# A change to a kernel

A Trainium2 kernel in raw Bass. Each change is traced through the code before it is run; then its result is given, and at the end why.

## The inputs

From the reference program:

~~~python
kernel_name = 'mk_cond_resid_d4_seqx_r4_b38c88'
~~~

The reference program's inputs, by name, type and shape:

~~~text
x: float32 [128, 64, 256]
cond_1024: float32 [128, 256]
itok_BxS_2_50255: int32 [128, 64]
L0_cond_W_z: float32 [256, 256]
L0_cond_U_z: float32 [256, 256]
L0_cond_C_z: float32 [256, 256]
L0_cond_b_z: float32 [256]
L0_cond_W_r: float32 [256, 256]
L0_cond_U_r: float32 [256, 256]
L0_cond_C_r: float32 [256, 256]
L0_cond_b_r: float32 [256]
L0_cond_W: float32 [256, 256]
L0_cond_U: float32 [256, 256]
L0_cond_C: float32 [256, 256]
L0_cond_b: float32 [256]
L1_cond_time_maa_k: float32 [256]
L1_cond_time_maa_r: float32 [256]
L1_cond_w_recept: float32 [256, 256]
L1_cond_w_key: float32 [16, 256, 512]
L1_cond_w_value: float32 [16, 512, 256]
L2_cond_W: float32 [256, 512]
L2_cond_b: float32 [256]
L2_cond_alpha: float32 [256]
L3_cond_Wx: float32 [256, 256]
L3_cond_Wh: float32 [256, 256]
L3_cond_b: float32 [256]
~~~

## The kernel

This version passes the check below. Parts that the changes do not touch are left out, as marked.

~~~python
import numpy as np
from contextlib import ExitStack
import concourse.bass as bass
import concourse.mybir as mybir
F32 = mybir.dt.float32
F32R = mybir.dt.float32r
I32 = mybir.dt.int32
ALU = mybir.AluOpType
ACT = mybir.ActivationFunctionType
AX = mybir.AxisListType
P = 128
B, T, D = 128, 64, 256
K = D // P
W = K * B
NP = T // 2
E, F = 16, 512
C = B * T // E
FT = F // P
ST = C // P
NSLOT = E * C
# ... lines 21 to 36 stand in the diff
            return scope[0].enter_context(nc.sbuf_tensor(name, shape, dt))
        def sem(name):
            return ctx.enter_context(nc.semaphore(name))
        bank = [ctx.enter_context(nc.psum_tensor(f"bank{i}", [P, 512], F32)) for i in range(8)]
# ... lines 41 to 67 stand in the diff
            count = sb("count", [P, E * T])
            total, before = sb("total", [P, E]), sb("before", [P, E])
# ... lines 70 to 92 stand in the diff
            h3 = sb("h3", [P, 4, W])
            g2 = sb("g2", [P, W])
            gz, pre, hl = sb("gz", [P, W]), sb("pre", [P, W]), sb("hl", [P, W])
# ... lines 96 to 102 stand in the diff
        ws_hi, ws_lo = sem("ws_hi"), sem("ws_lo")
        x_hi, x_lo = sem("x_hi"), sem("x_lo")
        h_ready = sem("h_ready")
        proj_mm = [sem(f"proj_mm_{g}") for g in "rzh"]
        cond_in = [sem(f"cond_in_{g}") for g in "rzh"]
        r_mm, z_mm, c_mm = sem("r_mm"), sem("z_mm"), sem("c_mm")
        r_sig, z_sig, c_tanh = sem("r_sig"), sem("z_sig"), sem("c_tanh")
        rh_ready, wh_ready, ph_ready = sem("rh_ready"), sem("wh_ready"), sem("ph_ready")
        x1_ready, dx_ready, xk_ready = sem("x1_ready"), sem("dx_ready"), sem("xk_ready")
        tr_mm, row_ready, idx_ready = sem("tr_mm"), sem("row_ready"), sem("idx_ready")
        scat = [sem("scat0"), sem("scat1")]
        kv_in = [sem("kv_in0"), sem("kv_in1")]
        ein_in = [sem("ein_in0"), sem("ein_in1")]
        w_hi, w_lo = sem("w_hi"), sem("w_lo")
        einT_mm, ein_hi, ein_lo = sem("einT_mm"), sem("ein_hi"), sem("ein_lo")
        h_mm, rel_ready, sq_ready = sem("h_mm"), sem("rel_ready"), sem("sq_ready")
        hid_hi, hid_lo = sem("hid_hi"), sem("hid_lo")
        o_mm, o_ready = sem("o_mm"), sem("o_ready")
        y_out = [sem("y_out0"), sem("y_out1")]
        idy_ready = sem("idy_ready")
        gath = [sem(f"gath{i}") for i in range(4)]
        dx2_ready, xr_ready, xr_hi, xr_lo = sem("dx2_ready"), sem("xr_ready"), sem("xr_hi"), sem("xr_lo")
        rec_mm, rec_sig, yT_mm, ry_ready = sem("rec_mm"), sem("rec_sig"), sem("yT_mm"), sem("ry_ready")
        x2_ready, x2_hi, x2_lo = sem("x2_ready"), sem("x2_hi"), sem("x2_lo")
        x3_ready, x3_hi, x3_lo = sem("x3_ready"), sem("x3_hi"), sem("x3_lo")
        x2_used, x3_used = sem("x2_used"), sem("x3_used")
        h2_ready, h3_ready, hl_ready = sem("h2_ready"), sem("h3_ready"), sem("hl_ready")
# ... lines 130 to 135 stand in the diff
            return bass.ds(t * W + W, W)
        def pair(n, before=0):
            return bass.ds(n * 2 * W + (1 - before) * W, 2 * W)
        def half(k):
            return slice(k * B, (k + 1) * B)
        def split_of(tile):
            return lambda c, k: tile[:, c, :, k, :]
        block = ctx.enter_context(nc.Block())
        @block.sync
# ... lines 145 to 155 stand in the diff
            def load_rows(e, u):
                sp.dma_start(ein[:, u, :, :],
                             rows[bass.ds(e * C, C), :].rearrange("(s p) d -> p s d", p=P)).then_inc(ein_in[u], 16)
            def store(e, u):
                sp.wait_ge(o_ready, (e + 1) * 2)
                sp.dma_start(yrows[bass.ds(e * C, C), :].rearrange("(s p) d -> p s d", p=P),
                             yo[:, u, :, :]).then_inc(y_out[u], 16)
            load_kv(0, 0)
# ... lines 164 to 170 stand in the diff
                for u in range(2):
                    sp.wait_ge(w_lo, (2 * n + u - 1) * 2)
                    load_kv(2 * n + u, u)
                    sp.wait_ge(einT_mm, (2 * n + u - 1) * K)
# ... lines 175 to 178 left out
            with sp.Fori(0, NP) as n:
                sp.wait_ge(out_ready, n + 1)
                sp.dma_start(out[:, bass.ds(n * 2 * W, 2 * W)], xs[:, pair(n)]).then_inc(stored, 16)
            sp.wait_ge(stored, 16 * NP)
        @block.tensor
# ... lines 184 to 209 stand in the diff
                for k in range(K):
                    mm = pe.transpose(TR[:, k * P:(k + 1) * P], xk[:, half(k)], ident[:, :])
                mm.then_inc(tr_mm, 1)
            def pair_a(n, q):
                xn = split_of(xsp[:, 1 - q, :, :, :, :])
# ... lines 215 to 240 stand in the diff
                prod_split(gates[g][0], m, split_of(xsp[:, 0, :, :, :, :])).then_inc(proj_mm[g], 1)
            pe.wait_ge(um_in, 16)
            pe.wait_ge(v_ready, 3)
            pair_a(0, 0)
            pair_a(1, 1)
            with pe.Fori(1, NP // 2 - 1) as i:
                pair_a(2 * i, 0)
                pair_a(2 * i + 1, 1)
# ... lines 249 to 254 stand in the diff
                wait_past(pe, ein_lo, e * K)
                for k in range(K):
                    for s in range(ST):
                        mm = pe.transpose(TT[k][:, s * P:(s + 1) * P], ein[:, u, s, k * P:(k + 1) * P], ident[:, :])
                    mm.then_inc(einT_mm, 1)
            def hidden(e, u):
                pe.wait_ge(ein_lo, (e + 1) * K)
                pe.wait_ge(w_lo, e * 2 + 1)
                for f in range(FT):
                    wait_past(pe, rel_ready, e * FT + f - 1)
                    for k in range(K):
                        for a, b in ((HI, HI), (HI, LO), (LO, HI)):
                            mm = pe.matmul(HB[f % 2][:, :], wkr[:, u, a, k, f * P:(f + 1) * P], einr[:, b, k, :],
                                           start=k == 0 and (a, b) == (HI, HI), stop=k == K - 1 and a == LO)
                    mm.then_inc(h_mm, 1)
            def project(e, u):
                pe.wait_ge(w_lo, (e + 1) * 2)
                wait_past(pe, o_ready, (e - 1) * 2)
                for f in range(FT):
                    pe.wait_ge(hid_lo, e * FT + f + 1)
                    for s in range(ST):
                        for a, b in ((HI, HI), (HI, LO), (LO, HI)):
                            mm = pe.matmul(OB[2 * u + s // 2][:, (s % 2) * D:(s % 2 + 1) * D],
                                           hidr[:, a, f, s * P:(s + 1) * P], wvr[:, u, b, f, :],
                                           start=f == 0 and s % 2 == 0 and (a, b) == (HI, HI),
                                           stop=f == FT - 1 and a == LO, skip_group_check=True)
                mm.then_inc(o_mm, 1)
            def experts(i, last=False):
                for u in range(2):
                    hidden(2 * i + u, u)
# ... lines 285 to 300 stand in the diff
                    pe.wait_ge(gath[2 * q + s], count * 16)
                    for k in range(K):
                        mm = pe.transpose(Y[q][:, s * W + k * B:s * W + (k + 1) * B],
                                          yrow[:, 2 * q + s, k * P:(k + 1) * P], ident[:, :])
                mm.then_inc(yT_mm, 1)
            def proj2(n, q):
                pe.wait_ge(x2_lo, n + 1)
                prod_split(G[q], S_L2, split_of(x2s)).then_inc(x2_used, 1)
            def proj3(n, q):
                pe.wait_ge(x3_lo, n + 1)
# ... lines 311 to 320 stand in the diff
                if exists(n + 1):
                    proj2(n + 1, 1 - q)
# ... lines 323 to 325 left out
                    step3(2 * n - 3, q, 1)
                if exists(n):
# ... lines 328 to 334 stand in the diff
            pe.wait_ge(o_ready, E * 2)
            for n in range(-AHEAD, 4):
                pair_c(n, n % 2, n // 2)
            with pe.Fori(2, NP // 2 - 2) as i:
                pair_c(2 * i, 0, i)
                pair_c(2 * i + 1, 1, i)
            for n in range(NP - AHEAD, NP + 2):
                pair_c(n, n % 2, n // 2)
        @block.scalar
# ... lines 344 to 359 stand in the diff
                act.activation(wr[:, m, HI, :, :], wsrc[:, m, :, :], ACT.Copy).then_inc(ws_hi, 1)
            def split_x(n, q):
                own_wait()
                act.wait_ge(x_in, (n + 1) * 16)
                wait_past(act, proj_mm[2], n - 1)
                act.activation(xsp[:, q, HI, :, :, :].rearrange("p s k b -> p (s k b)"),
                               xs[:, pair(n)], ACT.Copy).then_inc(x_hi, 1)
            def row_out(t, u, sent):
                act.wait_ge(tr_mm, t + 1)
                wait_past(act, scat[u], sent * 16)
                act.activation(row[:, u, :], TR[:, 0:D], ACT.Copy).then_inc(row_ready, 1)
            def pair_a(n, q):
                for s in range(2):
                    t = 2 * n + s
                    for g, (dst, f, mm, done) in enumerate(((rg, ACT.Sigmoid, r_mm, r_sig),
                                                            (zg, ACT.Sigmoid, z_mm, z_sig),
# ... lines 376 to 387 stand in the diff
            pair_a(0, 0)
            pair_a(1, 1)
            with act.Fori(1, NP // 2 - 1) as i:
                pair_a(2 * i, 0)
                pair_a(2 * i + 1, 1)
            act.wait_ge(wrest_in, 32)
            split_matrix(3)
            pair_a(NP - 2, 0)
            split_matrix(4)
# ... lines 397 to 402 stand in the diff
                    act.wait_ge(einT_mm, e * K + k + 1)
                    if k == 0:
                        wait_past(act, h_mm, e * FT)
                    act.activation(einr[:, HI, k, :], TT[k][:, :], ACT.Copy).then_inc(ein_hi, 1)
            def expert(e, u, sent, last=False):
                for f in range(FT):
                    act.wait_ge(h_mm, e * FT + f + 1)
                    wait_past(act, sq_ready, e * FT + f - 1)
# ... lines 411 to 415 left out
                for j in range(2):
                    act.activation(yo[:, u, 2 * j:2 * j + 2, :].rearrange("p s d -> p (s d)"),
                                   OB[2 * u + j][:, :], ACT.Copy).then_inc(o_ready, 1)
# ... lines 419 to 421 left out
            with act.Fori(1, E // 2 - 1) as i:
                expert(2 * i, 0, i)
# ... lines 424 to 439 stand in the diff
                wait_past(act, x2_used, n)
                act.activation(flat(x2s, HI), xs[:, pair(n)], ACT.Copy).then_inc(x2_hi, 1)
            def high_x3(n):
                own_wait()
                act.wait_ge(x3_ready, 2 * n + 2)
                wait_past(act, x3_used, n)
                act.activation(flat(x3s, HI), xs[:, pair(n)], ACT.Copy).then_inc(x3_hi, 1)
# ... lines 447 to 462 left out
            def pair_c(n, q):
# ... lines 464 to 467 left out
                if exists(n - 2):
# ... lines 469 to 475 stand in the diff
                if exists(n):
                    gate2(2 * n + 1, q, 1)
                if exists(n + 2):
# ... lines 479 to 485 stand in the diff
            with act.Fori(2, NP // 2 - 2) as i:
                pair_c(2 * i, 0)
                pair_c(2 * i + 1, 1)
            for n in range(NP - AHEAD, NP + 2):
                pair_c(n, n % 2)
        @block.vector
        def _(dve):
            gates = [bank[0:2], bank[2:4], bank[4:6]]
# ... lines 494 to 499 stand in the diff
                dve.wait_ge(ws_hi, m + 1)
                low(wr[:, m, LO, :, :], wsrc[:, m, :, :], wr[:, m, HI, :, :], ws_lo)
            def low_x(n, q):
# ... lines 503 to 508 stand in the diff
            dve.wait_ge(c_in, 32)
            for g, v in enumerate((V_BR, V_BZ, V_BH)):
                dve.wait_ge(v_mm, g + 1)
                for k in range(K):
                    a = dve.tensor_scalar(v2[:, g, k, :, :],
                                          gates[g][1][:, half(k)].unsqueeze(1).broadcast_to([P, 2, B]),
                                          vec[:, v, k:k + 1], None, ALU.add)
                a.then_inc(v_ready, 1)
            dve.wait_ge(v_ready, 3)
            def add_cond(g, n, q):
                dve.wait_ge(proj_mm[g], n + 1)
                bk = gates[g][q]
# ... lines 521 to 525 left out
            def mix(t, u):
                dve.wait_ge(dx_ready, t + 1)
                wait_past(dve, tr_mm, t)
                for k in range(K):
                    a = dve.scalar_tensor_tensor(xk[:, half(k)], dx[:, u, half(k)], vec[:, V_MK, k:k + 1],
                                                 xs[:, bass.ds(t * W + W + k * B, B)], ALU.mult, ALU.add)
                a.then_inc(xk_ready, 1)
            def pair_a(n, q):
                for s in range(2):
                    t = 2 * n + s
# ... lines 536 to 555 stand in the diff
                        else:
                            add_cond(1, n + 1, 1 - q)
# ... lines 558 to 597 stand in the diff
            pair_a(1, 1)
            with dve.Fori(1, NP // 2 - 1) as i:
# ... lines 600 to 602 left out
            pair_a(NP - 2, 0)
            low_matrix(4)
# ... lines 605 to 610 stand in the diff
                    dve.wait_ge(ein_hi, e * K + k + 1)
                    low(einr[:, LO, k, :], TT[k][:, :], einr[:, HI, k, :], ein_lo)
            def expert(e, last=False):
                for f in range(FT):
# ... lines 615 to 621 stand in the diff
                    dve.wait_ge(hid_hi, e * FT + f + 1)
                    low(hidr[:, LO, f, :], sq, hidr[:, HI, f, :], hid_lo)
                if not last:
# ... lines 625 to 629 left out
            expert(E - 1, last=True)
            Y = bank[6:8]
            dve.wait_ge(y_out[0], 16 * (E // 2))
# ... lines 633 to 652 stand in the diff
                dve.tensor_tensor(rr[:, q, :], Y[q][:, :], rr[:, q, :], ALU.mult).then_inc(ry_ready, 1)
            def low_x2(n):
                dve.wait_ge(x2_hi, n + 1)
                low(flat(x2s, LO), xs[:, pair(n)], flat(x2s, HI), x2_lo)
# ... lines 657 to 668 left out
            def add_h2(t, s):
                dve.wait_ge(h2_ready, t + 2)
                dve.tensor_tensor(xs[:, at(t)], xs[:, at(t)], h2[:, s, :], ALU.add).then_inc(x3_ready, 1)
            def pair_c(n, q):
# ... lines 673 to 677 left out
                    gate_y(n + 2, q)
# ... lines 679 to 687 stand in the diff
                if exists(n + 2):
# ... lines 689 to 698 left out
            for n in range(NP - AHEAD, NP + 2):
                pair_c(n, n % 2)
        @block.gpsimd
# ... lines 702 to 712 stand in the diff
                               base=0, channel_multiplier=0).then_inc(consts, 1)
            pool.affine_select(lower[:, :], lower[:, :], pattern=[[1, P]], compare_op=ALU.is_gt, fill=0.0,
                               base=0, channel_multiplier=-1).then_inc(consts, 1)
            pool.affine_select(ident[:, :], ident[:, :], pattern=[[-1, P]], compare_op=ALU.not_equal, fill=1.0,
                               base=0, channel_multiplier=1).then_inc(consts, 1)
            last_slot, zero_row = pool.to_reg(NSLOT - 1), pool.to_reg(NSLOT)
            def step_a(t, u):
                own_wait()
# ... lines 721 to 743 left out
            with pool.Fori(2, NP) as n:
                step_a(2 * n, 0)
                scatter(2 * n - 1, 1, n - 1)
# ... lines 747 to 755 stand in the diff
                for j, wide in enumerate((wkr, wvr)):
                    part = [wide[:, u, c, :, :].rearrange("p a b -> p (a b)") for c in (HI, LO)]
                    pool.sem_inc(pool_paced, 1)
# ... lines 759 to 774 stand in the diff
                wait_past(pool, yT_mm, n - 1)
                pool.tensor_copy(idx[:, u:u + 1], slot_i[:, bass.ds(t, 1)]).then_inc(idy_ready, 1)
# ... lines 777 to 780 left out
            def add_y(n, q):
                pool.wait_ge(ry_ready, n + 1)
                if exists(n + 1):
                    pool.wait_ge(dx2_ready, n + 2)
                pool.sem_inc(pool_paced, 1)
                pool.tensor_tensor(xs[:, pair(n)], xs[:, pair(n)], rr[:, q, :], ALU.add).then_inc(x2_ready, 1)
            def add_h3(n, q):
                own_wait()
                pool.wait_ge(h3_ready, 2 * n + 3)
                pool.tensor_tensor(xs[:, pair(n)], xs[:, pair(n)],
# ... lines 791 to 797 stand in the diff
                if exists(n + 4):
# ... lines 799 to 802 left out
            pool.wait_ge(y_out[0], 16 * (E // 2))
            pool.wait_ge(y_out[1], 16 * (E // 2))
# ... lines 805 to 811 left out
def _halves(a):
    return a.reshape(K, P, -1).transpose(1, 0, 2)
def kernel(x, cond_1024, itok_BxS_2_50255, L0_cond_W_z, L0_cond_U_z, L0_cond_C_z, L0_cond_b_z, L0_cond_W_r,
           L0_cond_U_r, L0_cond_C_r, L0_cond_b_r, L0_cond_W, L0_cond_U, L0_cond_C, L0_cond_b,
           L1_cond_time_maa_k, L1_cond_time_maa_r, L1_cond_w_recept, L1_cond_w_key, L1_cond_w_value,
           L2_cond_W, L2_cond_b, L2_cond_alpha, L3_cond_Wx, L3_cond_Wh, L3_cond_b):
    import concourse.bacc as bacc
# ... lines 819 to 825 stand in the diff
    laid = {
# ... lines 827 to 832 stand in the diff
        "w_key": a(L1_cond_w_key).reshape(E, K, P, F).transpose(2, 0, 1, 3).reshape(P, E * K * F),
        "w_value": a(L1_cond_w_value).reshape(E, FT, P, D).transpose(2, 0, 1, 3).reshape(P, E * FT * D),
    }
    laid = {n: np.ascontiguousarray(v) for n, v in laid.items()}
# ... lines 837 to 839 left out
    rows = nc.dram_tensor("rows", (NSLOT, D), F32, kind="Internal").ap()
    yrows = nc.dram_tensor("yrows", (NSLOT + 1, D), F32, kind="Internal").ap()
# ... lines 842 to 845 left out
~~~

## The check

Each version is built for the chip and then run in the instruction-level simulator with its race detector on. The run must end, and the outputs must be finite and agree with the reference within bounds. A version can fail by a data race, a semaphore race, a deadlock, NaN or inf, wrong values, a read of memory that it has not written, or a refusal by the build. The simulator fills memory that was never written with NaN and refuses most reads of bytes that still belong to an earlier tile. The race detector takes semaphore waits and drains, with what follows from them, as order. Queue order serves between TensorE's matmuls and transposes, except in the row-tile case below; on another engine it does not order a compute instruction's write after an earlier compute instruction's read, whatever the distance. It also counts as data races, when nothing orders them, two engines on one PSUM bank and 32-partition quadrant, reads included; two matmuls from different row tiles of one tiling mode into one bank and quadrant; and two Pool instructions in which different Q7 cores both read or both write the same 16 partitions, the cores being counted from each operand's start partition. A wait on an engine's compute instruction covers its earlier compute instructions. Most reads of SBUF or PSUM bytes last written under another tensor's name are refused, padding included.

## Change 1, to the kernel above

~~~diff
--- before.py
+++ after.py
@@ -21,16 +21,18 @@
 HASH = 5099 % E
 NVEC = 8
 V_BZ, V_BR, V_BH, V_MK, V_MR, V_B2, V_AL, V_B3 = range(NVEC)
-C_R, C_Z, C_H, U_R, U_Z, U_H, L2_H, L3_H = range(8)
+C_R, C_Z, C_H = range(3)
+U_R, U_Z, U_H, L2_H, L3_H = range(5)
 S_R, S_Z, S_H, S_REC, S_L2, S_L3 = range(6)
 HI, LO = 0, 1
 AHEAD = 4
+EARLY = 2
 def wait_past(eng, sem, count):
     if not isinstance(count, int) or count > 0:
         eng.wait_ge(sem, count)
-def exists(m, end=NP):
-    return not isinstance(m, int) or 0 <= m < end
-def build(nc, x, cond, ids, mats, smats, vecs, w_key, w_value, out, rows, yrows):
+def exists(m, end=NP, start=0):
+    return not isinstance(m, int) or start <= m < end
+def build(nc, x, cond, ids, cmats, mats, smats, vecs, w_key, w_value, out, rows, yrows):
     with ExitStack() as ctx:
         scope = [ctx]
         def sb(name, shape, dt=F32):
@@ -41,27 +43,24 @@
         def pair_of(bk):
             return bk[:, :].rearrange("p (o s b) -> p o s b", o=K, s=2)
         xs = sb("xs", [P, (T + 1) * W])
-        wm = sb("wm", [P, 8, K, D])
+        wm = sb("wm", [P, 5, K, D])
         wr = sb("wr", [P, 6, 2, K, D], F32R)
         vec = sb("vec", [P, NVEC, K])
         leak = sb("leak", [P, K])
         leak_t = sb("leak_t", [P, W])
         ident = sb("ident", [P, P])
-        zeros = sb("zeros", [P, D])
         slot_i = sb("slot_i", [P, T], I32)
         idx = sb("idx", [P, 4], I32)
         wkv = sb("wkv", [P, 2, 2, K * F])
+        ein = sb("ein", [P, 2, ST, D])
+        rr = sb("rr", [P, 2, 2 * W])
+        dx2 = sb("dx2", [P, 2 * W])
+        xr = sb("xr", [P, 2 * W])
+        xrs = sb("xrs", [P, 2, 2, K, B], F32R)
         with ExitStack() as phase:
             scope[0] = phase
-            wsrc = sb("wsrc", [P, 6, K, D])
-            v2 = sb("v2", [P, 3, K, 2, B])
-            xsp = sb("xsp", [P, 2, 2, 2, K, B], F32R)
-            h = sb("h", [P, 2, W])
-            rg, zg, hh = sb("rg", [P, K, B]), sb("zg", [P, K, B]), sb("hh", [P, K, B])
-            rh, wh, ph = sb("rh", [P, W]), sb("wh", [P, W]), sb("ph", [P, W])
-            dx = sb("dx", [P, 2, W])
-            xk = sb("xk", [P, W])
-            row = sb("row", [P, 2, D])
+            wc = sb("wc", [P, 3, K, D])
+            zeros = sb("zeros", [P, D])
             onehot = sb("onehot", [P, E, T])
             eidx = sb("eidx", [P, E, T])
             carry = sb("carry", [P, E * T])
@@ -70,23 +69,33 @@
             lower = sb("lower", [P, P])
             id_i = sb("id_i", [P, T], I32)
             ef, pos, keep, slot_f = (sb(n, [P, T]) for n in ("ef", "pos", "keep", "slot_f"))
+        scope[0] = ctx
+        wkr = sb("wkr", [P, 2, 2, K, F], F32R)
+        wvr = sb("wvr", [P, 2, 2, FT, D], F32R)
         with ExitStack() as phase:
             scope[0] = phase
-            ein = sb("ein", [P, 2, ST, D])
+            wsrc = sb("wsrc", [P, 6, K, D])
+            v2 = sb("v2", [P, 3, K, 2, B])
+            xsp = sb("xsp", [P, 2, 2, 2, K, B], F32R)
+            h = sb("h", [P, 2, W])
+            rg = sb("rg", [P, K, B])
+            zg = sb("zg", [P, K, B])
+            hh = sb("hh", [P, K, B])
+            wh = sb("wh", [P, W])
+            dx = sb("dx", [P, 2, W])
+            xk = sb("xk", [P, W])
+            row = sb("row", [P, 2, D])
+            warm = sb("warm", [P, 1])
+        with ExitStack() as phase:
+            scope[0] = phase
             einr = sb("einr", [P, 2, K, C], F32R)
-            wkr = sb("wkr", [P, 2, 2, K, F], F32R)
-            wvr = sb("wvr", [P, 2, 2, FT, D], F32R)
             hrel = sb("hrel", [P, 2, C])
-            hsq = sb("hsq", [P, 2, C])
+            hsq = sb("hsq", [P, C])
             hidr = sb("hidr", [P, 2, FT, C], F32R)
             yo = sb("yo", [P, 2, ST, D])
         with ExitStack() as phase:
             scope[0] = phase
             yrow = sb("yrow", [P, 4, D])
-            rr = sb("rr", [P, 2, 2 * W])
-            dx2 = sb("dx2", [P, 2 * W])
-            xr = sb("xr", [P, 2 * W])
-            xrs = sb("xrs", [P, 2, 2, K, B], F32R)
             x2s = sb("x2s", [P, 2, 2, K, B], F32R)
             x3s = sb("x3s", [P, 2, 2, K, B], F32R)
             h2 = sb("h2", [P, 2, W])
@@ -96,7 +105,7 @@
         x_in, c_in, id_in = sem("x_in"), sem("c_in"), sem("id_in")
         cm_in, um_in, ws_in, wrest_in = sem("cm_in"), sem("um_in"), sem("ws_in"), sem("wrest_in")
         zfill, zeros_set = sem("zfill"), sem("zeros_set")
-        consts, const_step = sem("consts"), sem("const_step")
+        consts, const_step, warmed = sem("consts"), sem("const_step"), sem("warmed")
         route_step = sem("route_step")
         total_ready, before_mm, slots_ready = sem("total_ready"), sem("before_mm"), sem("slots_ready")
         v_mm, v_ready = sem("v_mm"), sem("v_ready")
@@ -130,6 +139,7 @@
         g_mm, g_sig, gz_ready, pre_ready = sem("g_mm"), sem("g_sig"), sem("gz_ready"), sem("pre_ready")
         p3_mm, out_ready, stored = sem("p3_mm"), sem("out_ready"), sem("stored")
         pool_paced = sem("pool_paced")
+        FIRST = 4
         ZPARTS = 4
         ZR = NSLOT // ZPARTS
         def at(t):
@@ -145,11 +155,22 @@
         def _(sp):
             sp.dma_start(xs[:, 0:W], cond).then_inc(c_in, 16)
             sp.dma_start(vec[:, :, :], vecs).then_inc(c_in, 16)
+            sp.dma_start(xs[:, pair(0)], x[:, 0:2 * W]).then_inc(x_in, 16)
             sp.dma_start(wsrc[:, 0:3, :, :], smats[:, 0:3, :, :]).then_inc(ws_in, 16)
-            sp.dma_start(xs[:, pair(0)], x[:, 0:2 * W]).then_inc(x_in, 16)
-            with sp.Fori(1, NP) as n:
+            sp.dma_start(wm[:, U_R:U_H + 1, :, :], mats[:, U_R:U_H + 1, :, :]).then_inc(um_in, 16)
+            for n in range(1, FIRST):
+                sp.wait_ge(x_in, n * 16)
+                sp.dma_start(xs[:, pair(n)], x[:, n * 2 * W:(n + 1) * 2 * W]).then_inc(x_in, 16)
+            sp.wait_ge(zeros_set, 1)
+            for i in range(ZPARTS):
+                sp.dma_start(rows[i * ZR:(i + 1) * ZR, :].rearrange("(p s) d -> p s d", p=P),
+                             zeros[:, :].unsqueeze(1).broadcast_to([P, ZR // P, D])).then_inc(zfill, 16)
+            sp.dma_start(yrows[NSLOT:NSLOT + 1, :], zeros[0:1, :]).then_inc(zfill, 16)
+            with sp.Fori(FIRST, NP) as n:
                 sp.wait_ge(x_in, n * 16)
                 sp.dma_start(xs[:, pair(n)], x[:, bass.ds(n * 2 * W, 2 * W)]).then_inc(x_in, 16)
+            sp.dma_start(wsrc[:, 3:6, :, :], smats[:, 3:6, :, :]).then_inc(wrest_in, 16)
+            sp.dma_start(wm[:, L2_H:L3_H + 1, :, :], mats[:, L2_H:L3_H + 1, :, :]).then_inc(wrest_in, 16)
             def load_kv(e, u):
                 sp.dma_start(wkv[:, u, 0, :], w_key[:, bass.ds(e * K * F, K * F)]).then_inc(kv_in[u], 16)
                 sp.dma_start(wkv[:, u, 1, :], w_value[:, bass.ds(e * FT * D, FT * D)]).then_inc(kv_in[u], 16)
@@ -164,7 +185,6 @@
             load_kv(1, 1)
             sp.wait_ge(scat[0], 16 * NP)
             sp.wait_ge(scat[1], 16 * NP)
-            sp.wait_ge(ws_lo, 6)
             load_rows(0, 0)
             load_rows(1, 1)
             with sp.Fori(1, E // 2) as n:
@@ -184,26 +204,27 @@
         def _(pe):
             gates = [bank[0:2], bank[2:4], bank[4:6]]
             MISC, TR = bank[6], bank[7]
-            def prod32(dst, m, rhs, start):
+            def prod32(dst, w, rhs, start):
                 for o in range(K):
                     for k in range(K):
-                        mm = pe.matmul(dst(o), wm[:, m, k, o * P:(o + 1) * P], rhs(k),
+                        mm = pe.matmul(dst(o), w[:, k, o * P:(o + 1) * P], rhs(k),
                                        start=start and o == 0 and k == 0, stop=k == K - 1, skip_group_check=True)
                 return mm
-            def prod_split(bk, m, rhs, halves=range(K)):
-                for o in halves:
-                    for k in range(K):
-                        for a, b in ((HI, HI), (HI, LO), (LO, HI)):
-                            mm = pe.matmul(pair_of(bk)[:, o, :, :], wr[:, m, a, k, o * P:(o + 1) * P], rhs(b, k),
-                                           start=o == 0 and k == 0 and (a, b) == (HI, HI),
-                                           stop=False, skip_group_check=True)
+            def prod_split(bk, m, rhs, first=0, last=6 * K):
+                passes = [(o, k, a, b) for o in range(K) for k in range(K) for a, b in ((HI, HI), (HI, LO), (LO, HI))]
+                for o, k, a, b in passes[first:last]:
+                    mm = pe.matmul(pair_of(bk)[:, o, :, :], wr[:, m, a, k, o * P:(o + 1) * P], rhs(b, k),
+                                   start=(o, k, a, b) == (0, 0, HI, HI), stop=False, skip_group_check=True)
                 return mm
             def step_of(bk, s):
                 return lambda o: pair_of(bk)[:, o, s, :]
             pe.wait_ge(c_in, 32)
             pe.wait_ge(cm_in, 16)
             for g, m in enumerate((C_R, C_Z, C_H)):
-                prod32(lambda o: gates[g][1][:, half(o)], m, lambda k: xs[:, half(k)], True).then_inc(v_mm, 1)
+                prod32(lambda o: gates[g][1][:, half(o)], wc[:, m, :, :], lambda k: xs[:, half(k)], True).then_inc(v_mm, 1)
+                if g == 0:
+                    pe.wait_ge(total_ready, 1)
+                    pe.matmul(MISC[:, 0:E], lower[:, :], total[:, :], start=True, stop=True).then_inc(before_mm, 1)
             def turn_rows(t):
                 pe.wait_ge(xk_ready, t + 1)
                 wait_past(pe, row_ready, t)
@@ -215,26 +236,27 @@
                 for s in range(2):
                     t = 2 * n + s
                     pe.wait_ge(h_ready, t + 1)
+                    more = exists(n + 1)
                     for g, (m, done) in enumerate(((U_R, r_mm), (U_Z, z_mm), (U_H, c_mm))):
                         if s == 0:
                             pe.wait_ge(cond_in[g], n + 1)
                         if g == 2:
+                            if more and s == 0:
+                                pe.wait_ge(x_lo, n + 2)
+                                prod_split(gates[0][1 - q], S_R, xn, 0, 4)
+                            if more and s == 1:
+                                prod_split(gates[1][1 - q], S_Z, xn, 6, 10)
                             pe.wait_ge(rh_ready, t + 1)
-                        rhs = (lambda k: rh[:, half(k)]) if g == 2 else (lambda k: h[:, s, half(k)])
-                        prod32(step_of(gates[g][q], s), m, rhs, False).then_inc(done, 1)
-                    if exists(n + 1):
-                        if s == 0:
-                            pe.wait_ge(x_lo, n + 2)
-                            prod_split(gates[0][1 - q], S_R, xn).then_inc(proj_mm[0], 1)
-                            prod_split(gates[1][1 - q], S_Z, xn, [0])
-                        else:
-                            prod_split(gates[1][1 - q], S_Z, xn, [1]).then_inc(proj_mm[1], 1)
-                            prod_split(gates[2][1 - q], S_H, xn).then_inc(proj_mm[2], 1)
-                    if exists(t - 1, T):
+                        rhs = (lambda k: rg[:, k, :]) if g == 2 else (lambda k: h[:, s, half(k)])
+                        prod32(step_of(gates[g][q], s), wm[:, m, :, :], rhs, False).then_inc(done, 1)
+                    if more and s == 0:
+                        prod_split(gates[0][1 - q], S_R, xn, 4).then_inc(proj_mm[0], 1)
+                        prod_split(gates[1][1 - q], S_Z, xn, 0, 6)
+                    if more and s == 1:
+                        prod_split(gates[1][1 - q], S_Z, xn, 10).then_inc(proj_mm[1], 1)
+                        prod_split(gates[2][1 - q], S_H, xn).then_inc(proj_mm[2], 1)
+                    if exists(t - 1, end=T):
                         turn_rows(t - 1)
-                    if isinstance(t, int) and t == 0:
-                        pe.wait_ge(total_ready, 1)
-                        pe.matmul(MISC[:, 0:E], lower[:, :], total[:, :], start=True, stop=True).then_inc(before_mm, 1)
             pe.wait_ge(x_lo, 1)
             for g, m in enumerate((S_R, S_Z, S_H)):
                 pe.wait_ge(ws_lo, g + 1)
@@ -249,6 +271,11 @@
             pair_a(NP - 2, 0)
             pair_a(NP - 1, 1)
             turn_rows(T - 1)
+            REC = bank[4]
+            def receptance(n):
+                pe.wait_ge(xr_lo, n + 1)
+                wait_past(pe, rec_sig, n)
+                prod_split(REC, S_REC, split_of(xrs)).then_inc(rec_mm, 1)
             TT, HB, OB = bank[0:2], bank[2:4], bank[4:8]
             def turn_in(e, u, n):
                 pe.wait_ge(ein_in[u], (n + 1) * 16)
@@ -285,16 +312,15 @@
                     if not (last and u):
                         turn_in(2 * i + u + 1, 1 - u, i + u)
                     project(2 * i + u, u)
+            for n in range(EARLY):
+                receptance(n)
             turn_in(0, 0, 0)
+            pe.wait_ge(rec_sig, EARLY)
             experts(0)
             with pe.Fori(1, E // 2 - 1) as i:
                 experts(i)
             experts(E // 2 - 1, last=True)
-            G, Q, REC, Y = bank[0:2], bank[2:4], bank[4], bank[6:8]
-            def receptance(n):
-                pe.wait_ge(xr_lo, n + 1)
-                wait_past(pe, rec_sig, n)
-                prod_split(REC, S_REC, split_of(xrs)).then_inc(rec_mm, 1)
+            G, Q, Y = bank[0:2], bank[2:4], bank[6:8]
             def turn_y(n, q, count):
                 wait_past(pe, ry_ready, n - 1)
                 for s in range(2):
@@ -311,10 +337,10 @@
                 prod_split(Q[q], S_L3, split_of(x3s)).then_inc(x3_used, 1)
             def step3(t, q, s):
                 pe.wait_ge(h3_ready, t + 1)
-                prod32(step_of(Q[q], s), L3_H, lambda k: h3[:, (2 * q + s - 1) % 4, half(k)], False).then_inc(p3_mm, 1)
+                prod32(step_of(Q[q], s), wm[:, L3_H, :, :], lambda k: h3[:, (2 * q + s - 1) % 4, half(k)], False).then_inc(p3_mm, 1)
             def step2(t, q, s):
                 pe.wait_ge(h2_ready, t + 1)
-                prod32(step_of(G[q], s), L2_H, lambda k: h2[:, 1 - s, half(k)], False).then_inc(g_mm, 1)
+                prod32(step_of(G[q], s), wm[:, L2_H, :, :], lambda k: h2[:, 1 - s, half(k)], False).then_inc(g_mm, 1)
             def pair_c(n, q, i):
                 if exists(n):
                     step2(2 * n, q, 0)
@@ -328,7 +354,7 @@
                     step2(2 * n + 1, q, 1)
                 if exists(n - 1):
                     proj3(n - 1, 1 - q)
-                if exists(n + 3):
+                if exists(n + 3, start=EARLY):
                     receptance(n + 3)
                 if exists(n - 1):
                     step3(2 * n - 2, 1 - q, 0)
@@ -344,16 +370,10 @@
         def _(act):
             def own_wait():
                 act.wait_ge(zeros_set, 1)
-            act.dma_start(wm[:, C_R:C_H + 1, :, :], mats[:, C_R:C_H + 1, :, :]).then_inc(cm_in, 16)
             act.dma_start(id_i[:, :], ids).then_inc(id_in, 16)
-            act.dma_start(wm[:, U_R:U_H + 1, :, :], mats[:, U_R:U_H + 1, :, :]).then_inc(um_in, 16)
+            act.dma_start(wc[:, :, :, :], cmats).then_inc(cm_in, 16)
             act.wait_ge(zeros_set, 1)
-            for i in range(ZPARTS):
-                act.dma_start(rows[i * ZR:(i + 1) * ZR, :].rearrange("(p s) d -> p s d", p=P),
-                              zeros[:, :].unsqueeze(1).broadcast_to([P, ZR // P, D])).then_inc(zfill, 16)
-            act.dma_start(yrows[NSLOT:NSLOT + 1, :], zeros[0:1, :]).then_inc(zfill, 16)
-            act.dma_start(wsrc[:, 3:6, :, :], smats[:, 3:6, :, :]).then_inc(wrest_in, 16)
-            act.dma_start(wm[:, L2_H:L3_H + 1, :, :], mats[:, L2_H:L3_H + 1, :, :]).then_inc(wrest_in, 16)
+            act.activation(warm[:, :], zeros[:, 0:1], ACT.Sigmoid).then_inc(warmed, 1)
             gates = [bank[0:2], bank[2:4], bank[4:6]]
             TR = bank[7]
             def split_matrix(m):
@@ -376,12 +396,12 @@
                                                             (hh, ACT.Tanh, c_mm, c_tanh))):
                         act.wait_ge(mm, t + 1)
                         act.activation(dst[:, :, :], pair_of(gates[g][q])[:, :, s, :], f).then_inc(done, 1)
-                    if exists(t - 1, T):
+                        if g == 1 and s == 0 and exists(n + 2):
+                            split_x(n + 2, q)
+                    if exists(t - 1, end=T):
                         row_out(t - 1, 1 - s, n - 1 + s)
-                    if s == 0 and exists(n + 2):
-                        split_x(n + 2, q)
+            split_x(0, 0)
             act.wait_ge(ws_in, 16)
-            split_x(0, 0)
             for m in range(3):
                 split_matrix(m)
             split_x(1, 1)
@@ -397,6 +417,26 @@
             split_matrix(5)
             pair_a(NP - 1, 1)
             row_out(T - 1, 1, NP - 1)
+            REC = bank[4]
+            act.wait_ge(slots_ready, 1)
+            act.wait_ge(v_ready, 3)
+            act.wait_ge(zfill, 16 * (ZPARTS + 1))
+            act.wait_ge(kv_in[0], 32)
+            for j, wide in enumerate((wkr, wvr)):
+                act.activation(wide[:, 0, HI, :, :].rearrange("p a b -> p (a b)"), wkv[:, 0, j, :], ACT.Copy)\
+                   .then_inc(w_hi, 1)
+            def flat(t, c):
+                return t[:, c, :, :, :].rearrange("p s k b -> p (s k b)")
+            def high_xr(n):
+                act.wait_ge(xr_ready, n + 1)
+                act.activation(flat(xrs, HI), xr[:, :], ACT.Copy).then_inc(xr_hi, 1)
+            def receptance(n, q):
+                act.wait_ge(rec_mm, n + 1)
+                act.activation(rr[:, q, :].rearrange("p (s k b) -> p k s b", s=2, k=K), pair_of(REC), ACT.Sigmoid)\
+                   .then_inc(rec_sig, 1)
+            for n in range(EARLY):
+                high_xr(n)
+                receptance(n, n % 2)
             TT, HB, OB = bank[0:2], bank[2:4], bank[4:8]
             def split_in(e):
                 for k in range(K):
@@ -424,16 +464,7 @@
                 expert(2 * i + 1, 1, i)
             expert(E - 2, 0, E // 2 - 1)
             expert(E - 1, 1, E // 2 - 1, last=True)
-            G, Q, REC = bank[0:2], bank[2:4], bank[4]
-            def flat(t, c):
-                return t[:, c, :, :, :].rearrange("p s k b -> p (s k b)")
-            def high_xr(n):
-                act.wait_ge(xr_ready, n + 1)
-                act.activation(flat(xrs, HI), xr[:, :], ACT.Copy).then_inc(xr_hi, 1)
-            def receptance(n, q):
-                act.wait_ge(rec_mm, n + 1)
-                act.activation(rr[:, q, :].rearrange("p (s k b) -> p k s b", s=2, k=K), pair_of(REC), ACT.Sigmoid)\
-                   .then_inc(rec_sig, 1)
+            G, Q = bank[0:2], bank[2:4]
             def high_x2(n):
                 own_wait()
                 act.wait_ge(x2_ready, n + 1)
@@ -469,7 +500,7 @@
                     state3(2 * n - 4, q, 0, n - 2)
                 if exists(n):
                     state2(2 * n, 0)
-                if exists(n + 3):
+                if exists(n + 3, start=EARLY):
                     high_xr(n + 3)
                 if exists(n - 2):
                     state3(2 * n - 3, q, 1, n - 2)
@@ -479,7 +510,7 @@
                     high_x2(n + 2)
                 if exists(n):
                     state2(2 * n + 1, 1)
-                if exists(n + 3):
+                if exists(n + 3, start=EARLY):
                     receptance(n + 3, 1 - q)
             for n in range(-AHEAD, 4):
                 pair_c(n, n % 2)
@@ -494,6 +525,38 @@
             MISC = bank[6]
             dve.memset(zeros[:, :], 0.0).then_inc(zeros_set, 1)
             dve.memset(h[:, 0, :], 0.0).then_inc(h_ready, 1)
+            chain = [0]
+            def link(ins):
+                chain[0] += 1
+                ins.then_inc(route_step, 1)
+                dve.wait_ge(route_step, chain[0])
+            def route():
+                dve.wait_ge(id_in, 16)
+                link(dve.tensor_single_scalar(id_i[:, :], id_i[:, :], E - 1, ALU.bitwise_and))
+                link(dve.tensor_single_scalar(id_i[:, :], id_i[:, :], float(HASH), ALU.mult))
+                link(dve.tensor_single_scalar(id_i[:, :], id_i[:, :], E - 1, ALU.bitwise_and))
+                link(dve.tensor_copy(ef[:, :], id_i[:, :]))
+                dve.wait_ge(consts, 1)
+                link(dve.tensor_tensor(onehot[:, :, :], eidx[:, :, :],
+                                       ef[:, :].unsqueeze(1).broadcast_to([P, E, T]), ALU.is_equal))
+                dve.wait_ge(consts, 2)
+                link(dve.tensor_tensor_scan(count[:, :], carry[:, :], onehot[:, :, :].rearrange("p e t -> p (e t)"),
+                                            0.0, ALU.mult, ALU.add))
+                count3 = count[:, :].rearrange("p (e t) -> p e t", t=T)
+                dve.tensor_copy(total[:, :], count3[:, :, T - 1:T].rearrange("p e t -> p (e t)"))\
+                   .then_inc(total_ready, 1)
+            def place():
+                count3 = count[:, :].rearrange("p (e t) -> p e t", t=T)
+                dve.wait_ge(before_mm, 1)
+                link(dve.tensor_copy(before[:, :], MISC[:, 0:E]))
+                link(dve.tensor_tensor(count3, count3, before[:, :].unsqueeze(2).broadcast_to([P, E, T]), ALU.add))
+                link(dve.tensor_tensor(count3, count3, onehot[:, :, :], ALU.mult))
+                link(dve.tensor_reduce(pos[:, :], count3.rearrange("p e t -> p t e"), AX.X, ALU.add))
+                link(dve.tensor_single_scalar(keep[:, :], pos[:, :], float(C), ALU.is_le))
+                link(dve.tensor_scalar(slot_f[:, :], ef[:, :], float(C), float(-1 - NSLOT), ALU.mult, ALU.add))
+                link(dve.tensor_tensor(slot_f[:, :], slot_f[:, :], pos[:, :], ALU.add))
+                link(dve.tensor_tensor(slot_f[:, :], slot_f[:, :], keep[:, :], ALU.mult))
+                dve.tensor_scalar(slot_i[:, :], slot_f[:, :], float(NSLOT), None, ALU.add).then_inc(slots_ready, 1)
             def low(dst, src, high, done):
                 dve.tensor_tensor(dst, src, high.bitcast(F32), ALU.subtract).then_inc(done, 1)
             def low_matrix(m):
@@ -503,6 +566,8 @@
                 dve.wait_ge(x_hi, n + 1)
                 f = [xsp[:, q, c, :, :, :].rearrange("p s k b -> p (s k b)") for c in (HI, LO)]
                 low(f[LO], xs[:, pair(n)], f[HI], x_lo)
+            route()
+            place()
             low_x(0, 0)
             for m in range(3):
                 low_matrix(m)
@@ -536,20 +601,22 @@
                     hp, hn = h[:, s, :], h[:, 1 - s, :]
                     dve.wait_ge(h_ready, t + 1)
                     dve.wait_ge(r_sig, t + 1)
-                    dve.tensor_tensor(rh[:, :], rg[:, :, :].rearrange("p k b -> p (k b)"), hp, ALU.mult)\
+                    r = rg[:, :, :].rearrange("p k b -> p (k b)")
+                    dve.tensor_tensor(r, r, hp, ALU.mult)\
                        .then_inc(rh_ready, 1)
                     z = zg[:, :, :].rearrange("p k b -> p (k b)")
                     dve.wait_ge(z_sig, t + 1)
                     dve.scalar_tensor_tensor(wh[:, :], z, 1.0, hp, ALU.subtract, ALU.mult).then_inc(wh_ready, 1)
-                    if exists(t - 1, T):
+                    if exists(t - 1, end=T):
                         mix(t - 1, 1 - s)
                     dve.wait_ge(c_tanh, t + 1)
-                    dve.tensor_tensor(ph[:, :], z, hh[:, :, :].rearrange("p k b -> p (k b)"), ALU.mult)\
+                    c = hh[:, :, :].rearrange("p k b -> p (k b)")
+                    dve.tensor_tensor(c, z, c, ALU.mult)\
                        .then_inc(ph_ready, 1)
                     dve.wait_ge(wh_ready, t + 1)
                     dve.wait_ge(ph_ready, t + 1)
                     wait_past(dve, x1_ready, t)
-                    dve.tensor_tensor(hn, ph[:, :], wh[:, :], ALU.subtract).then_inc(h_ready, 1)
+                    dve.tensor_tensor(hn, c, wh[:, :], ALU.subtract).then_inc(h_ready, 1)
                     if exists(n + 1):
                         if s == 0:
                             add_cond(0, n + 1, 1 - q)
@@ -558,40 +625,7 @@
                             add_cond(2, n + 1, 1 - q)
                     if s == 0 and exists(n + 2):
                         low_x(n + 2, q)
-            chain = [0]
-            def link(ins):
-                chain[0] += 1
-                ins.then_inc(route_step, 1)
-                dve.wait_ge(route_step, chain[0])
-            def route():
-                dve.wait_ge(id_in, 16)
-                link(dve.tensor_single_scalar(id_i[:, :], id_i[:, :], E - 1, ALU.bitwise_and))
-                link(dve.tensor_single_scalar(id_i[:, :], id_i[:, :], float(HASH), ALU.mult))
-                link(dve.tensor_single_scalar(id_i[:, :], id_i[:, :], E - 1, ALU.bitwise_and))
-                link(dve.tensor_copy(ef[:, :], id_i[:, :]))
-                dve.wait_ge(consts, 4)
-                link(dve.tensor_tensor(onehot[:, :, :], eidx[:, :, :],
-                                       ef[:, :].unsqueeze(1).broadcast_to([P, E, T]), ALU.is_equal))
-                link(dve.tensor_tensor_scan(count[:, :], carry[:, :], onehot[:, :, :].rearrange("p e t -> p (e t)"),
-                                            0.0, ALU.mult, ALU.add))
-                count3 = count[:, :].rearrange("p (e t) -> p e t", t=T)
-                dve.tensor_copy(total[:, :], count3[:, :, T - 1:T].rearrange("p e t -> p (e t)"))\
-                   .then_inc(total_ready, 1)
-            def place():
-                count3 = count[:, :].rearrange("p (e t) -> p e t", t=T)
-                dve.wait_ge(before_mm, 1)
-                link(dve.tensor_copy(before[:, :], MISC[:, 0:E]))
-                link(dve.tensor_tensor(count3, count3, before[:, :].unsqueeze(2).broadcast_to([P, E, T]), ALU.add))
-                link(dve.tensor_tensor(count3, count3, onehot[:, :, :], ALU.mult))
-                link(dve.tensor_reduce(pos[:, :], count3.rearrange("p e t -> p t e"), AX.X, ALU.add))
-                link(dve.tensor_single_scalar(keep[:, :], pos[:, :], float(C), ALU.is_le))
-                link(dve.tensor_scalar(slot_f[:, :], ef[:, :], float(C), float(-1 - NSLOT), ALU.mult, ALU.add))
-                link(dve.tensor_tensor(slot_f[:, :], slot_f[:, :], pos[:, :], ALU.add))
-                link(dve.tensor_tensor(slot_f[:, :], slot_f[:, :], keep[:, :], ALU.mult))
-                dve.tensor_scalar(slot_i[:, :], slot_f[:, :], float(NSLOT), None, ALU.add).then_inc(slots_ready, 1)
-            route()
             pair_a(0, 0)
-            place()
             link(dve.tensor_scalar(leak[:, :], vec[:, V_AL, :], -1.0, 1.0, ALU.mult, ALU.add))
             dve.tensor_copy(leak_t[:, :].rearrange("p (k b) -> p k b", k=K),
                             leak[:, :].unsqueeze(2).broadcast_to([P, K, B])).then_inc(v_ready, 1)
@@ -605,6 +639,28 @@
             low_matrix(5)
             pair_a(NP - 1, 1)
             mix(T - 1, 1)
+            for j, wide in enumerate((wkr, wvr)):
+                part = [wide[:, 0, c, :, :].rearrange("p a b -> p (a b)") for c in (HI, LO)]
+                dve.wait_ge(w_hi, j + 1)
+                low(part[LO], wkv[:, 0, j, :], part[HI], w_lo)
+            def flat(t, c):
+                return t[:, c, :, :, :].rearrange("p s k b -> p (s k b)")
+            def mix_r(n):
+                wait_past(dve, xr_lo, n)
+                dve.wait_ge(dx2_ready, n + 1)
+                xr3, dx3 = (v[:, :].rearrange("p (s k b) -> p s k b", s=2, k=K) for v in (xr, dx2))
+                x3 = xs[:, pair(n)].rearrange("p (s k b) -> p s k b", s=2, k=K)
+                for k in range(K):
+                    a = dve.scalar_tensor_tensor(xr3[:, :, k, :], dx3[:, :, k, :], vec[:, V_MR, k:k + 1],
+                                                 x3[:, :, k, :], ALU.mult, ALU.add)
+                a.then_inc(xr_ready, 1)
+            def low_xr(n):
+                dve.wait_ge(xr_hi, n + 1)
+                low(flat(xrs, LO), xr[:, :], flat(xrs, HI), xr_lo)
+            mix_r(0)
+            for n in range(EARLY):
+                low_xr(n)
+                mix_r(n + 1)
             TT = bank[0:2]
             def low_in(e):
                 for k in range(K):
@@ -615,7 +671,8 @@
                     dve.wait_ge(rel_ready, e * FT + f + 1)
                     if f == 0:
                         wait_past(dve, o_mm, e)
-                    sq = hsq[:, f % 2, :]
+                    sq = hsq[:, :]
+                    wait_past(dve, hid_lo, e * FT + f)
                     dve.tensor_tensor(sq, hrel[:, f % 2, :], hrel[:, f % 2, :], ALU.mult).then_inc(sq_ready, 1)
                     dve.wait_ge(sq_ready, e * FT + f + 1)
                     dve.tensor_copy(hidr[:, HI, f, :], sq).then_inc(hid_hi, 1)
@@ -633,20 +690,6 @@
             dve.wait_ge(y_out[1], 16 * (E // 2))
             dve.tensor_copy(h2[:, 1, :], xs[:, 0:W]).then_inc(h2_ready, 1)
             dve.tensor_copy(h3[:, 3, :], xs[:, 0:W]).then_inc(h3_ready, 1)
-            def flat(t, c):
-                return t[:, c, :, :, :].rearrange("p s k b -> p (s k b)")
-            def mix_r(n):
-                wait_past(dve, xr_lo, n)
-                dve.wait_ge(dx2_ready, n + 1)
-                xr3, dx3 = (v[:, :].rearrange("p (s k b) -> p s k b", s=2, k=K) for v in (xr, dx2))
-                x3 = xs[:, pair(n)].rearrange("p (s k b) -> p s k b", s=2, k=K)
-                for k in range(K):
-                    a = dve.scalar_tensor_tensor(xr3[:, :, k, :], dx3[:, :, k, :], vec[:, V_MR, k:k + 1],
-                                                 x3[:, :, k, :], ALU.mult, ALU.add)
-                a.then_inc(xr_ready, 1)
-            def low_xr(n):
-                dve.wait_ge(xr_hi, n + 1)
-                low(flat(xrs, LO), xr[:, :], flat(xrs, HI), xr_lo)
             def gate_y(n, q):
                 dve.wait_ge(yT_mm, n + 1)
                 dve.wait_ge(rec_sig, n + 1)
@@ -679,9 +722,9 @@
                 if exists(n):
                     add_h2(2 * n, 0)
                     decay(2 * n + 1, 1)
-                if exists(n + 3):
+                if exists(n + 3, start=EARLY):
                     low_xr(n + 3)
-                if exists(n + 4):
+                if exists(n + 4, start=EARLY + 1):
                     mix_r(n + 4)
                 if exists(n):
                     inner(2 * n + 1)
@@ -702,11 +745,11 @@
         def _(pool):
             def own_wait():
                 pool.wait_ge(zeros_set, 1)
+            pool.iota(eidx[:, :, :], [[1, E], [0, T]], base=0, channel_multiplier=0,
+                      allow_small_or_imprecise_dtypes=True).then_inc(consts, 1)
             pool.memset(carry[:, :], 1.0).then_inc(const_step, 1)
             pool.memset(lower[:, :], 1.0).then_inc(const_step, 1)
             pool.memset(ident[:, :], 0.0).then_inc(const_step, 1)
-            pool.iota(eidx[:, :, :], [[1, E], [0, T]], base=0, channel_multiplier=0,
-                      allow_small_or_imprecise_dtypes=True).then_inc(consts, 1)
             pool.wait_ge(const_step, 3)
             carry3 = carry[:, :].rearrange("p (e t) -> p e t", t=T)
             pool.affine_select(carry3, carry3, pattern=[[0, E], [1, T]], compare_op=ALU.is_gt, fill=0.0,
@@ -747,9 +790,13 @@
                 step_a(2 * n + 1, 1)
                 scatter(2 * n, 0, n)
             scatter(T - 1, 1, NP - 1)
-            pool.wait_ge(scat[0], 16 * NP)
-            pool.wait_ge(scat[1], 16 * NP)
-            pool.wait_ge(ws_lo, 6)
+            def deltas(n):
+                wait_past(pool, xr_ready, n)
+                own_wait()
+                pool.tensor_tensor(dx2[:, :], xs[:, pair(n, before=1)], xs[:, pair(n)], ALU.subtract)\
+                    .then_inc(dx2_ready, 1)
+            for n in range(EARLY + 1):
+                deltas(n)
             def split_weights(e, u, n):
                 pool.wait_ge(kv_in[u], (n + 1) * 32)
                 wait_past(pool, o_mm, e - 1)
@@ -759,16 +806,11 @@
                     pool.tensor_copy(part[HI], wkv[:, u, j, :]).then_inc(w_hi, 1)
                     pool.wait_ge(w_hi, e * 2 + j + 1)
                     pool.tensor_tensor(part[LO], wkv[:, u, j, :], part[HI].bitcast(F32), ALU.subtract).then_inc(w_lo, 1)
-            split_weights(0, 0, 0)
+            pool.wait_ge(w_lo, 2)
             split_weights(1, 1, 0)
             with pool.Fori(1, E // 2) as i:
                 split_weights(2 * i, 0, i)
                 split_weights(2 * i + 1, 1, i)
-            def deltas(n):
-                wait_past(pool, xr_ready, n)
-                own_wait()
-                pool.tensor_tensor(dx2[:, :], xs[:, pair(n, before=1)], xs[:, pair(n)], ALU.subtract)\
-                    .then_inc(dx2_ready, 1)
             def gather(n, q, s, done):
                 t, u = 2 * n + s, 2 * q + s
                 wait_past(pool, gath[u], done * 16)
@@ -791,7 +833,7 @@
                                    h3[:, 2 * q:2 * q + 2, :].rearrange("p s w -> p (s w)"), ALU.add)\
                     .then_inc(out_ready, 1)
             def pair_c(n, q, i):
-                if exists(n + 4):
+                if exists(n + 4, start=EARLY + 1):
                     deltas(n + 4)
                 if exists(n + 2):
                     add_y(n + 2, q)
@@ -819,7 +861,8 @@
     from concourse.bass_utils import run_bass_kernel_spmd
     a = np.asarray
     l2 = a(L2_cond_W).T
-    mats = [L0_cond_C_r, L0_cond_C_z, L0_cond_C, L0_cond_U_r, L0_cond_U_z, L0_cond_U, l2[:D], L3_cond_Wh]
+    cmats = [L0_cond_C_r, L0_cond_C_z, L0_cond_C]
+    mats = [L0_cond_U_r, L0_cond_U_z, L0_cond_U, l2[:D], L3_cond_Wh]
     smats = [L0_cond_W_r, L0_cond_W_z, L0_cond_W, a(L1_cond_w_recept).T, l2[D:], L3_cond_Wx]
     vecs = [L0_cond_b_z, L0_cond_b_r, L0_cond_b, L1_cond_time_maa_k, L1_cond_time_maa_r, L2_cond_b, L2_cond_alpha,
             L3_cond_b]
@@ -827,6 +870,7 @@
         "x": a(x).reshape(B, T, K, P).transpose(3, 1, 2, 0).reshape(P, T * W),
         "cond": a(cond_1024).reshape(B, K, P).transpose(2, 1, 0).reshape(P, W),
         "ids": a(itok_BxS_2_50255),
+        "cmats": np.stack([_halves(a(m)) for m in cmats], 1),
         "mats": np.stack([_halves(a(m)) for m in mats], 1),
         "smats": np.stack([_halves(a(m)) for m in smats], 1),
         "vecs": np.stack([a(v).reshape(K, P).T for v in vecs], 1),
~~~

### Trace

1. The hunks in order.
- Names: `U_*`, `L2_H` and `L3_H` renumbered, `EARLY = 2`, `exists` gains `start`, `cmats` is added.
- SBUF: `wm` drops to 5 matrices. `ein, rr, dx2, xr, xrs` become permanent. Phase one holds `wc, zeros` and the routing tiles; `wkr, wvr` follow it permanently. `rh`, `ph` go, `warm` comes, `hsq` is halved.
- Semaphore `warmed`, constant `FIRST = 4`.
- SP: load order, zero fills moved here, one `ws_lo` wait removed.
- PE: `prod32` takes a weight view, `prod_split` takes pass ranges, `lower` × `total` moves between the C_R and C_Z products, projections are cut up, and two receptances run before the experts on bank 4.
- ACT: DMAs moved, warm-up Sigmoid, earlier `split_x`, first weight split, early receptances.
- DVE: `route()` and `place()` first, with waits `consts >= 1` and `>= 2`; in-place products; first weight LO; early `mix_r`; one `hsq`.
- Pool: `iota` first, early `deltas`, `split_weights(0,0,0)` removed.
- Host: `cmats` laid out.

2. Space. Permanent tiles up to `xrs`: 66560 + 10240 + 24576 + 64 + 8 + 1024 + 512 + 256 + 16 + 16384 + 8192 + 4096 + 2048 + 2048 + 4096 = 140120 bytes. `wkr` + `wvr` add 32768, giving 172888. Phase two: 12288 + 6144 + 8192 + 2048 + 3072 + 1024 + 2048 + 1024 + 2048 + 4 = 37892, total 210780. Phase three: 8192 + 4096 + 2048 + 16384 + 8192 = 38912, total 211800. The Trainium skill's SBUF page gives about 208 KiB usable, 212992 bytes. It fits with about 1,200 to spare, less some padding.

3. Can `wkr`/`wvr` overwrite live phase-one data? Phase one is 6144 + 1024 + 4·4096 + 128 + 512 + 256 + 1024 = 25472 bytes, under 32768, so only these two lie on it. ACT writes them first, after `slots_ready 1`, `v_ready 3`, `zfill 80` and `kv_in[0] 32`. `v_ready` covers PE's reads of `wc` through `v_mm`, `slots_ready` covers DVE routing and PE's read of `lower` through `before_mm`, and `zfill` covers the DMA reads of `zeros`. DVE follows on `w_hi`, and Pool on `w_lo 2`. The overlay closes.

4. Constants. Pool now issues: `iota` of `eidx` (`consts` = 1), memsets of `carry`, `lower`, `ident` (`const_step` 3), select on `carry3` (`consts` = 2), select on `lower` (`consts` = 3), select on `ident` (`consts` = 4). The old DVE code had `dve.wait_ge(consts, 4)` before `onehot`. The new code has `dve.wait_ge(consts, 1)` before `onehot` and `dve.wait_ge(consts, 2)` before the scan. DVE itself reads `eidx` (1) and `carry` (2), so its own reads are ordered.

5. Who orders `lower` for PE? PE waits `c_in 32`, `cm_in 16`, issues the C_R product, then:
`pe.wait_ge(total_ready, 1)`
`pe.matmul(MISC[:, 0:E], lower[:, :], total[:, :], start=True, stop=True)`.
`total_ready` comes from DVE's `tensor_copy(total...)`. Before it DVE waited `id_in 16`, `route_step` values and `consts 2`. A wait for 2 covers the `iota`, the memsets and the `carry3` select. It does not cover the later select on `lower`, which raises `consts` to 3.

6. Could another wait bring it in? `c_in` comes from SP DMAs with no earlier wait. `cm_in` comes from an ACT DMA issued before any ACT wait. `id_in` is the same. `route_step` is DVE's own. The PE lines from its `def` to this matmul are all printed and hold no `consts` wait. So Pool's in-place write of `lower` and PE's read of it have no chain between them. The old `consts 4` was what carried this order through `total_ready`. On a real schedule Pool may well be done by then, since `ids` has to arrive and the scan must run, but no wait enforces it. If the read came early it would see the all-ones memset or a partly selected triangle.

7. Is `ident` in the same position? PE's first transposes wait `xk_ready`, from DVE's `mix`, which waits `dx_ready`. The lines that raise `dx_ready`, in Pool's `step_a`, are left out. If it is raised on a Pool compute instruction, that wait covers the earlier select.

8. Start-up deadlock? PE needs `total_ready`, DVE needs `id_in` and `consts`, neither needing PE. DVE's `place` needs `before_mm`, which PE raises without `v_ready`. ACT's first wait is `zeros_set`, DVE's first instruction. No cycle.

9. Projection pieces with K = 2 have 12 passes. S_R runs 0..4 then 4..12; S_Z runs 0..6, 6..10, 10..12. Each pass appears once and `start` only on (0,0,HI,HI). Starting S_R before `rh_ready` touches `gates[0][1-q]`, from n = 1 on last read by ACT in the previous pair; `h_ready t+1` follows that Sigmoid, and for n = 0 PE has waited `v_ready 3`, behind DVE's reads. For n = 0, 1 and 30 the `x_lo` counts wanted are 2, 3 and 32; `low_x(n+1)` runs in pair n−1 or before. This closes.

10. In-place gates. DVE writes `rg` after `r_sig`, PE reads it after `rh_ready`, and ACT's next write waits `r_mm t+2`, a PE instruction after those reads. `hh` is written in place, read after `ph_ready`, and ACT's next write follows a `c_mm` that follows `h_ready`. Both close.

11. Early receptances. Pool deltas 0, 1, 2; DVE `mix_r(0)`, `low_xr(0)`, `mix_r(1)`, `low_xr(1)`, `mix_r(2)`. Later `low_xr` and `receptance` start at 2, `deltas` and `mix_r` at 3, with no gap. `rr` slots 0 and 1 match `1 - q` later. PE's `wait_ge(rec_sig, EARLY)` frees bank 4 before OB uses it.

12. Weights. `w_hi` and `w_lo` get 2 from ACT and DVE; Pool waits `w_lo 2`, then waits `w_hi 3`. SP's refill for n = 1, u = 0 waits `w_lo 2`, after expert 0's split. The single `hsq` waits `hid_lo e*FT + f` before reuse. All close.

13. Weighing. The one fault is the lost order between Pool's select on `lower` and PE's matmul. It depends on no branch and occurs once near the start. Whether values come out wrong depends on timing, but the check counts unordered accesses themselves. The remaining doubt is whether a detector credits increments that happened to land before the wait for 2 was met; the stated rule takes only what waits establish. Forecast: a data race on `lower`.

Verdict before the run: it fails with a data race (chance of passing: 14 in 100).

### Result

The version failed with a data race.

~~~text
RaceCondition: Single-core race (core 0)
READ(lower) without proper synchronization with prior op WRITE(lower) which is Pool instruction #11, but this READ is only synchronized with Pool instructions through #10.
Prior Instruction I-3793 :  PL TensorScalarAffineSelect out=[dt.float32@lower_set:[[128, 128], [1, 128]]] in=[R[Pool_zero], dt.float32@lower_set:[[128, 128], [1, 128]]] base=0 pattern=[[1, 128]] channel_multiplier=-1 compare_op=AluOpType.is_gt fill_value=nan  update:S[consts]++1
Current Instruction I-218 :  PE Matmult wait:S[total_ready]>=1 out=[dt.float32@bank6_set:[[512, 128], [1, 16]]] in=[dt.float32@total_set:[[16, 128], [1, 16]], dt.float32@lower_set:[[128, 128], [1, 128]]] start_tensor_calc=True stop_tensor_calc=True tile_size=(128, 128) tile_position=(0, 0)  update:S[before_mm]++1
~~~

## Trying a fix

Steps 4 to 6 found it: Pool instruction #11 is the in-place select on `lower`, which raises `consts` to 3, while `total_ready` carries only `consts` 2, so PE is ordered through #10. PE can wait itself; 4 also covers `ident`, step 7's left-out case, and leaves DVE's early start.

~~~diff
--- before.py
+++ after.py
@@ -224,4 +224,5 @@
                 prod32(lambda o: gates[g][1][:, half(o)], wc[:, m, :, :], lambda k: xs[:, half(k)], True).then_inc(v_mm, 1)
                 if g == 0:
+                    pe.wait_ge(consts, 4)
                     pe.wait_ge(total_ready, 1)
                     pe.matmul(MISC[:, 0:E], lower[:, :], total[:, :], start=True, stop=True).then_inc(before_mm, 1)
~~~

`consts` gets exactly four increments, the third on the select of `lower`, the fourth on that of `ident`, so the wait orders both before PE. Through `before_mm` and `slots_ready` the order also reaches ACT and DVE, whose `wkr` and `wvr` overwrite phase one. Pool's selects wait only for `const_step` 3, so no cycle arises, and no space is added. The remaining risk is a second race, hidden by the first, in the early receptances, weights or left-out lines. Chance of passing: 80 in 100.

The patched version passed the check.

The run confirms that PE's own wait gives the missing order and that no second fault is reported; the patched version was not run on a chip. The patch cures the fault and keeps DVE's early start. A count of 3 would suffice for `lower`; 4 also holds PE for the select on `ident`, giving up that overlap. That `ident` needed it is a guess at left-out `step_a` lines, untested alone. No other printed place needs mending.

## Why change 1 failed

The deciding rule, from the statement of the check, is that only semaphore waits and drains, with what follows from them, give order across engines. Before the change, DVE's `dve.wait_ge(consts, 4)` ahead of `onehot` protected PE's read through `total_ready`.

The Trainium skill's architecture overview calls unsynced concurrent access to one memory a real hazard. A chip that reached the matmul early would read the memset ones or a half-masked triangle and count wrong offsets (not run).

The trace in hindsight. The forecast was right. Steps 4 to 6 decided it and hold: they set the increments against the waits and ruled out every substitute.

Recounted and equal: 210780 and 211800 bytes, 25472 under 32768, twelve passes per `prod_split`, and `x_lo` 2, 3 and 32.

Step 7 rested on left-out lines of `step_a`. In the patched version PE's own wait for 4 covers `ident`, so that doubt falls away there. Step 3 closed the overlay without counting Pool's select on `lower`: in change 1 none of the four ACT waits it lists covers that write, and any other order for it rests on left-out lines. In the patched version `before_mm` and `slots_ready` carry it. Step 13's doubt is settled: the detector gave no credit beyond what the wait for 2 establishes.

To carry over. When one wait on a counting semaphore is split or lowered to what its own engine reads, list every other engine that relied on the old count through a later semaphore, and recount which increment covers each buffer that engine reads or overwrites.
